# A change to a kernel

A Trainium2 kernel in Tile for eight cores. Each change is traced through the code before it is run; then its result is given, and at the end why.

## The inputs

From the reference program:

~~~python
kernel_name = 'mk_macaron_d1_jaxref_r8_93d57e'
_drawn_inputs = setup_float32
def setup_float32(seed: int=0):
    np.random.seed(seed)
    _w = jnp.asarray
    def _L0_attn_setup():
        import jax, jax.numpy as jnp
        import numpy as np
        B, L, IN_DIM = (4, 256, 128)
        H, D = (16, 64)
        OUT_DIM = 128
        key = jax.random.key(0)
        k1, k2, k3 = jax.random.split(key, 3)
        inputs = jax.random.normal(k1, (B, L, IN_DIM), dtype=jnp.float32)
        W_qkv = jax.random.normal(k2, (IN_DIM, 3 * H * D), dtype=jnp.float32) * IN_DIM ** (-0.5)
        W_out = jax.random.normal(k3, (H * D, OUT_DIM), dtype=jnp.float32) * (H * D) ** (-0.5)
        return {'inputs': inputs, 'W_qkv': W_qkv, 'W_out': W_out}
    _L0_attn_in = _L0_attn_setup()
    def _L0_ffn_setup():
        import jax, jax.numpy as jnp
        import numpy as np
        E, K = (8, 4)
        B, S, D = (4, 128, 128)
        H = D * 2 * 4 // 3
        def _swiglu(u, w1, w2, w3):
            h = jnp.einsum('...d,hd->...h', u, w1)
            v = jnp.einsum('...d,hd->...h', u, w2)
            return jnp.einsum('...h,dh->...d', jax.nn.sigmoid(h) * h * v, w3)
        key = jax.random.key(0)
        ks = jax.random.split(key, 9)
        std = 0.02
        return {'x': jax.random.normal(ks[0], (B, S, D), jnp.float32), 'Wg': jax.random.normal(ks[1], (E, D), jnp.float32) * std, 'routing_bias': jnp.zeros((E,), jnp.float32), 'W1': jax.random.normal(ks[2], (E, H, D), jnp.float32) * std, 'W2': jax.random.normal(ks[3], (E, H, D), jnp.float32) * std, 'W3': jax.random.normal(ks[4], (E, D, H), jnp.float32) * std, 'Ws1': jax.random.normal(ks[5], (H, D), jnp.float32) * std, 'Ws2': jax.random.normal(ks[6], (H, D), jnp.float32) * std, 'Ws3': jax.random.normal(ks[7], (D, H), jnp.float32) * std}
    _L0_ffn_in = _L0_ffn_setup()
    _d = {'L0_attn_inputs': _L0_attn_in['inputs'], 'L0_attn_W_qkv': _L0_attn_in['W_qkv'], 'L0_attn_W_out': _L0_attn_in['W_out'], 'L0_ffn_Wg': _L0_ffn_in['Wg'], 'L0_ffn_routing_bias': _L0_ffn_in['routing_bias'], 'L0_ffn_W1': _L0_ffn_in['W1'], 'L0_ffn_W2': _L0_ffn_in['W2'], 'L0_ffn_W3': _L0_ffn_in['W3'], 'L0_ffn_Ws1': _L0_ffn_in['Ws1'], 'L0_ffn_Ws2': _L0_ffn_in['Ws2'], 'L0_ffn_Ws3': _L0_ffn_in['Ws3']}
    _x0 = _d['L0_attn_inputs']
    _d['L0_attn_inputs'] = jax.random.normal(jax.random.fold_in(jax.random.key(0), 1), (4, 512, 128), dtype=_x0.dtype)
    del _x0
    return _d
def setup_float32(seed=0):
    import zlib
    import numpy as np
    out = dict(_drawn_inputs(seed))
    spreads = {'L0_ffn_routing_bias': (0.0, 0.8)}
    factors = {'L0_ffn_Wg': 8.0,
     'L0_ffn_W1': 8.0,
     'L0_ffn_W2': 8.0,
     'L0_ffn_W3': 8.0,
     'L0_ffn_Ws1': 6.105,
     'L0_ffn_Ws2': 6.013,
     'L0_ffn_Ws3': 6.045}
    for name, (base, spread) in spreads.items():
        noise = np.random.default_rng([zlib.crc32(name.encode()), seed]).standard_normal(out[name].shape)
        drawn = base * np.exp(spread * noise) if base else spread * noise
        out[name] = jnp.asarray(drawn.astype(out[name].dtype))
    for name, factor in factors.items():
        out[name] = (out[name] * factor).astype(out[name].dtype)
    return out
def setup_inputs():
    return {k: jnp.asarray(v).astype(jnp.bfloat16) for k, v in setup_float32(0).items()}
~~~

## The kernel

This version passes the check below. Lines that stand in the diff are not repeated here, as marked.

~~~python
import numpy as np
import concourse.bass as bass
import concourse.tile as tile
from concourse import mybir
from concourse.masks import make_identity
from concourse.libnrt import PhysicalAddress, get_dma_mask_from_physical
F32, BF16 = mybir.dt.float32, mybir.dt.bfloat16
# ... lines 8 to 327 stand in the diff
~~~

## The check

Each version is built for the chip and then run in the instruction-level simulator with its race detector on. The run must end, and the outputs must be finite and agree with the reference within bounds. A version can fail by a data race, a semaphore race, a deadlock, NaN or inf, wrong values, a read of memory that it has not written, or a refusal by the build. The simulator fills memory that was never written with NaN and refuses most reads of bytes that still belong to an earlier tile. Tile gives a tile its slot at its first write; tiles of one tag take their slots in the order in which the code first writes them, while other ready work may be reordered; a deadlock over slots is found when the kernel is built.

## Change 1, to the kernel above

~~~diff
--- before.py
+++ after.py
@@ -8,320 +8,468 @@
 ACT = mybir.ActivationFunctionType
 ALU = mybir.AluOpType
 AX = mybir.AxisListType
+ENG = mybir.EngineType
 GROUP = [list(range(8))]
 H = 341
 C = 114
-W1O, W2O, W3O, WTOT = 0, 342, 684, 684 + 384
+W3O, WP = 2 * C, 2 * C + 128
 def input_shard_spec():
     every = ("core_a", "core_b", "hbm")
     return {
-        "L0_attn_inputs": (("core_a", "core_b"), None, None),
+        "L0_attn_inputs": (("core_a", "core_b"), "hbm", None),
         "L0_attn_W_out": ("hbm", None),
         "L0_ffn_W1": (every, None, None),
         "L0_ffn_W2": (every, None, None),
         "L0_ffn_W3": (every, None, None),
     }
 def mask_table():
-    out = np.zeros((2, 128, 128), np.float32)
-    i = np.arange(64)
-    for h in range(2):
-        tok = np.concatenate([64 * h + i, 64 * (1 - h) + i])
-        out[h] = (tok[:, None] <= tok[None, :]).astype(np.float32)
-    return out
+    tok = np.concatenate([np.arange(0, 128, 2), np.arange(1, 128, 2)])
+    return (tok[:, None] <= tok[None, :]).astype(np.float32)
 def kernel(tc, ins, outs):
     nc = tc.nc
     ins = {k: v[tuple(slice(None) for _ in v.shape)] for k, v in ins.items()}
     out = outs[0][:, :, :]
     with (
         tc.sbuf_pool(name="const", bufs=1) as const,
-        tc.sbuf_pool(name="work", bufs=1) as work,
         tc.sbuf_pool(name="roll", bufs=2) as roll,
+        tc.psum_pool(name="ps", bufs=1) as ps,
     ):
-        every = const.tile([128, 8, WTOT], BF16, name="every")
-        xrecv = const.tile([128, 256], BF16, name="xrecv")
-        yrecv = const.tile([128, 256], BF16, name="yrecv")
-        orecv = const.tile([128, 8, 256], BF16, name="orecv")
+        k = Kernel()
+        k.tc, k.nc, k.ins, k.out, k.const, k.roll, k.ps = tc, nc, ins, out, const, roll, ps
+        k.every = [const.tile([128, 8, WP], BF16, name=f"every{c}") for c in range(3)]
+        k.xrecv = const.tile([128, 256], BF16, name="xrecv")
+        k.yrecv = const.tile([128, 256], BF16, name="yrecv")
+        k.orecv = const.tile([128, 8, 256], BF16, name="orecv")
         with tc.collective(
             replica_groups=GROUP,
-            shared_outs=[every[:], xrecv[:], yrecv[:], orecv[:]],
-            sems=4,
+            shared_outs=[e[:] for e in k.every] + [k.xrecv[:], k.yrecv[:], k.orecv[:]],
+            sems=6,
         ) as cc:
-            s_w, s_x, s_y, s_o = cc.sems
-            body(tc, nc, ins, out, const, work, roll, cc, every, xrecv, yrecv, orecv, s_w, s_x, s_y, s_o)
-def pair_send(tc, cc, dst, src, sem):
-    for arm in tc.SwitchCoreId([mybir.EngineType.Pool], n=128):
-        me = arm.pa.phys
-        to = PhysicalAddress.from_phys(me ^ 1)
-        mask = get_dma_mask_from_physical(me, me ^ 1)
-        cc.remote_dma(dst, src, remote_sem=sem, pid=to.pnc, routing_id=to.rid, dma_engine_mask=mask)
-    cc.wait_inc(sem, 16, acquire=[dst])
-def body(tc, nc, ins, out, const, work, roll, cc, every, xrecv, yrecv, orecv, s_w, s_x, s_y, s_o):
-    ident = const.tile([128, 128], BF16, name="ident")
-    make_identity(nc, ident[:])
-    eps = const.tile([128, 1], F32, name="eps")
-    nc.vector.memset(eps[:], 1e-5)
-    pid = nc.gpsimd.partition_id()
-    half = nc.gpsimd.snap(pid % 2)
-    x0 = const.tile([128, 2, 128], BF16, name="x0")
-    xv = ins["L0_attn_inputs"][0].rearrange("(t pb two p) d -> two pb p t d", t=2, pb=2, two=2, p=64)
-    for pb in range(2):
-        nc.gpsimd.dma_start(
-            out=x0[pb * 64:(pb + 1) * 64, :, :],
-            in_=xv[bass.ds(half, 1), pb].rearrange("o p t d -> (o p) t d"),
-        )
-    def load_ffn(w1, w2, w3, tag):
-        raw = []
-        for nm, w, eng in (("a", w1, nc.sync), ("b", w2, nc.scalar)):
-            r = const.tile([128, 3, 128], BF16, name=f"raw{nm}{tag}")
-            nc.vector.memset(r[64:96, 2, :], 0.0)
-            eng.dma_start(out=r[:, 0:2, :], in_=w[0:256, :].rearrange("(c p) d -> p c d", p=128))
-            eng.dma_start(out=r[0:85, 2, :], in_=w[256:341, :])
-            raw.append(r)
-        r = const.tile([128, 342], BF16, name=f"rawc{tag}")
-        nc.vector.memset(r[:, 340:342], 0.0)
-        nc.sync.dma_start(out=r[:, 0:341], in_=w3)
-        raw.append(r)
-        return raw
-    raw_e = load_ffn(ins["L0_ffn_W1"][0], ins["L0_ffn_W2"][0], ins["L0_ffn_W3"][0], "e")
-    raw_s = load_ffn(ins["L0_ffn_Ws1"], ins["L0_ffn_Ws2"], ins["L0_ffn_Ws3"], "s")
-    wg = const.tile([8, 128], BF16, name="wg")
-    nc.scalar.dma_start(out=wg[:], in_=ins["L0_ffn_Wg"])
-    biasb = const.tile([128, 8], BF16, name="biasb")
-    nc.scalar.dma_start(out=biasb[:], in_=ins["L0_ffn_routing_bias"].unsqueeze(0).to_broadcast([128, 8]))
-    wqkv = const.tile([128, 3, 512], BF16, name="wqkv")
-    wv = ins["L0_attn_W_qkv"].rearrange("d (t two c) -> two d t c", t=3, two=2)
-    nc.gpsimd.dma_start(out=wqkv[:], in_=wv[bass.ds(half, 1)].rearrange("o d t c -> (o d) t c"))
-    mask = const.tile([128, 128], BF16, name="mask")
-    table = nc.inline_tensor(mask_table().astype(mybir.dt.np(BF16)), name="causal_table")
-    nc.gpsimd.dma_start(out=mask[:], in_=table[:, :, :][bass.ds(half, 1)].rearrange("o k q -> (o k) q"))
-    wo = const.tile([128, 4, 128], BF16, name="wo")
-    nc.sync.dma_start(out=wo[:], in_=ins["L0_attn_W_out"].rearrange("(c p) d -> p c d", p=128))
-    vaug = const.tile([128, 4, 8, 65], BF16, name="vaug")
-    nc.gpsimd.memset(vaug[:, :, :, 64:65], 1.0)
-    mine = const.tile([128, WTOT], BF16, name="mine")
-    shared = const.tile([128, WTOT], BF16, name="shared")
-    wgT = const.tile([128, 8], BF16, name="wgT")
-    nc.gpsimd.memset(mine[:, W3O:], 0.0)
-    def prep(raw, dst, psum):
-        pa = psum.tile([128, 2, 342], BF16, name="pa")
-        for i in range(2):
-            for c, n in enumerate((128, 128, 86)):
-                nc.tensor.transpose(pa[:, i, c * 128:c * 128 + n], raw[i][0:n, c, :], ident[0:n, 0:n])
-        pb = psum.tile([128, 3, 128], BF16, name="pb")
-        for c in range(3):
-            nc.tensor.transpose(pb[0:C, c, :], raw[2][:, c * C:(c + 1) * C], ident[:])
-        nc.vector.tensor_copy(dst[:, 0:684], pa[:].rearrange("p i n -> p (i n)"))
-        nc.scalar.copy(dst[0:C, W3O:], pb[0:C].rearrange("p c n -> p (c n)"))
-    with tc.psum_pool(name="ps0", bufs=1) as ps0:
-        prep(raw_e, mine, ps0)
-        inc_w = cc.remote_dma_broadcast_einops(
-            every[:], mine[:], remote_sem=s_w, repeat="R p f -> S p R f")
-        cc.wait_inc(s_w, inc_w, acquire=[every[:]])
-        prep(raw_s, shared, ps0)
-        pg = ps0.tile([128, 8], BF16, name="pg")
-        nc.tensor.transpose(pg[:], wg[:], ident[0:8, 0:8])
-        nc.vector.tensor_copy(wgT[:], pg[:])
-    def layernorm(x, tag):
-        st = work.tile([128, 2, 6], F32, name=f"st{tag}")
-        mv = work.tile([128, 2, 2], F32, name=f"mv{tag}")
-        rs = work.tile([128, 2], F32, name=f"rs{tag}")
-        xn = work.tile([128, 2, 128], BF16, name=f"xn{tag}")
+            k.cc = cc
+            k.s_w, (k.s_x, k.s_y, k.s_o) = cc.sems[0:3], cc.sems[3:6]
+            with tc.manual_schedule(engines={ENG.PE, ENG.Activation, ENG.DVE, ENG.Pool, ENG.SP}):
+                k.run()
+class Kernel:
+    def bank(self, name, dt=F32):
+        return self.ps.tile([128, 512], dt, name=name, bufs={"A": 4, "B": 2, "C": 2}[name])
+    def pair_send(self, dst, src, sem):
+        for arm in self.tc.SwitchCoreId([ENG.Pool], n=128):
+            me = arm.pa.phys
+            to = PhysicalAddress.from_phys(me ^ 1)
+            mask = get_dma_mask_from_physical(me, me ^ 1)
+            self.cc.remote_dma(dst, src, remote_sem=sem, pid=to.pnc, routing_id=to.rid, dma_engine_mask=mask)
+        self.cc.wait_inc(sem, 16, acquire=[dst])
+    def ln_stats(self, x, tag):
+        nc, const = self.nc, self.const
+        st = const.tile([128, 2, 6], F32, name=f"st{tag}")
+        mv = const.tile([128, 2, 2], F32, name=f"mv{tag}")
+        rs = const.tile([128, 2], F32, name=f"rs{tag}")
         for t in range(2):
             nc.vector.bn_stats(out=st[:, t, :], in_=x[:, t, :])
+        for t in range(2):
             nc.vector.bn_aggr(out=mv[:, t, :], in_=st[:, t, :])
-        nc.scalar.activation(out=rs[:], in_=mv[:, :, 1], func=ACT.Sqrt, bias=eps[:])
-        nc.vector.reciprocal(out=rs[:], in_=rs[:])
+        nc.scalar.activation(out=rs[:], in_=mv[:, :, 1], func=ACT.Ln, bias=self.eps[:])
+        nc.scalar.activation(out=rs[:], in_=rs[:], func=ACT.Exp, scale=-0.5)
+        return mv, rs
+    def ln_apply(self, x, mv, rs, tag):
+        nc = self.nc
+        xn = self.const.tile([128, 2, 128], BF16, name=f"xn{tag}")
+        pt = self.bank("B", BF16)
         for t in range(2):
             nc.vector.tensor_scalar(
                 out=xn[:, t, :], in0=x[:, t, :], scalar1=mv[:, t, 0:1], scalar2=rs[:, t:t + 1],
                 op0=ALU.subtract, op1=ALU.mult)
-        return xn
-    def ffn(x, xout, tag):
-        xn = layernorm(x, tag)
-        with (
-            tc.psum_pool(name=f"pm{tag}", bufs=1) as pm,
-            tc.psum_pool(name=f"p1{tag}", bufs=2) as p1,
-            tc.psum_pool(name=f"p2{tag}", bufs=2) as p2,
-        ):
-            xT = work.tile([128, 256], BF16, name=f"xT{tag}")
-            pt = pm.tile([128, 256], BF16, name="misc")
-            for t in range(2):
-                nc.tensor.transpose(pt[:, t * 128:(t + 1) * 128], xn[:, t, :], ident[:])
-            nc.vector.tensor_copy(xT[:], pt[:])
-            gp = pm.tile([128, 2, 8], F32, name="misc")
-            for t in range(2):
-                nc.tensor.matmul(gp[:, t, :], lhsT=xT[:, t * 128:(t + 1) * 128], rhs=wgT[:], start=True, stop=True)
-            gate = work.tile([128, 2, 8], F32, name=f"gate{tag}")
+            nc.tensor.transpose(pt[:, t * 128:(t + 1) * 128], xn[:, t, :], self.ident[:])
+        return pt
+    def gate(self, xT, tag):
+        nc, const = self.nc, self.const
+        gp = self.bank("B")
+        for t in range(2):
+            nc.tensor.matmul(gp[:, t * 8:t * 8 + 8], lhsT=xT[:, t * 128:(t + 1) * 128], rhs=self.wgT[:],
+                             start=True, stop=True)
+        gate = const.tile([128, 2, 8], F32, name=f"gate{tag}")
+        nc.vector.tensor_tensor(
+            out=gate[:], in0=gp[:, 0:16].rearrange("p (t e) -> p t e", t=2),
+            in1=self.biasb[:].unsqueeze(1).to_broadcast([128, 2, 8]), op=ALU.add)
+        top = const.tile([128, 2, 8], F32, name=f"top{tag}")
+        ex = const.tile([128, 2, 8], F32, name=f"ex{tag}")
+        sel = const.tile([128, 2, 8], F32, name=f"sel{tag}")
+        for t in range(2):
+            nc.vector.max(out=top[:, t, :], in_=gate[:, t, :])
+        nc.vector.tensor_tensor(
+            out=ex[:], in0=gate[:], in1=top[:, :, 0:1].to_broadcast([128, 2, 8]), op=ALU.subtract)
+        th = const.tile([128, 2, 8], F32, name=f"th{tag}")
+        den = const.tile([128, 2, 8], F32, name=f"den{tag}")
+        nc.scalar.activation(out=th[:], in_=ex[:], func=ACT.Tanh, scale=0.5)
+        nc.vector.tensor_tensor(
+            out=sel[:], in0=gate[:], in1=top[:, :, 3:4].to_broadcast([128, 2, 8]), op=ALU.is_ge)
+        nc.vector.tensor_scalar(out=den[:], in0=th[:], scalar1=-1.0, scalar2=1.0, op0=ALU.mult, op1=ALU.add)
+        nc.vector.reciprocal(out=den[:], in_=den[:])
+        nc.vector.scalar_tensor_tensor(
+            out=ex[:], in0=th[:], scalar=1.0, in1=den[:], op0=ALU.add, op1=ALU.mult)
+        nc.vector.tensor_tensor(out=sel[:], in0=sel[:], in1=ex[:], op=ALU.mult)
+        tot = const.tile([128, 2], F32, name=f"tot{tag}")
+        nc.vector.tensor_reduce(out=tot[:], in_=sel[:], axis=AX.X, op=ALU.add)
+        nc.vector.reciprocal(out=tot[:], in_=tot[:])
+        return sel, tot
+    def wsl(self, e, c, lo, n, rows=128):
+        return self.shared[0:rows, c, lo:lo + n] if e < 0 else self.every[c][0:rows, e, lo:lo + n]
+    def h1(self, unit, xT):
+        h = self.bank("A")
+        for i, (e, c) in enumerate(unit):
+            self.nc.tensor.matmul(h[0:C, i * 256:(i + 1) * 256], lhsT=self.wsl(e, c, 0, C), rhs=xT[:],
+                                  start=True, stop=True)
+        n = len(unit) * 256
+        s = self.roll.tile([128, 512], BF16, name="s", bufs=4)
+        self.nc.scalar.activation(out=s[0:C, 0:n], in_=h[0:C, 0:n], func=ACT.Silu)
+        return s
+    def h2(self, unit, s, rhs):
+        h = self.bank("B")
+        for i, (e, c) in enumerate(unit):
+            self.nc.tensor.matmul(h[0:C, i * 256:(i + 1) * 256], lhsT=self.wsl(e, c, C, C), rhs=rhs(e),
+                                  start=True, stop=True)
+        n = len(unit) * 256
+        g = self.roll.tile([128, 512], BF16, name="g", bufs=4)
+        self.nc.vector.tensor_tensor(out=g[0:C, 0:n], in0=s[0:C, 0:n], in1=h[0:C, 0:n], op=ALU.mult)
+        return g
+    def w3(self, acc, g, i, e, c, first, last):
+        for t in range(2):
+            self.nc.tensor.matmul(
+                acc[:, t * 128:(t + 1) * 128], lhsT=g[0:C, i * 256 + t * 128:i * 256 + (t + 1) * 128],
+                rhs=self.wsl(e, c, W3O, 128, C), start=(first and t == 0), stop=last, skip_group_check=True)
+    def run(self):
+        nc, tc, cc, ins, const, roll = self.nc, self.tc, self.cc, self.ins, self.const, self.roll
+        nc.scalar.preload_act_table_set("natural_log_exp_and_others")
+        raw1 = {}
+        raw3 = {}
+        for s in "es":
+            for m in "12":
+                raw1[s + m] = const.tile([128, 3, 128], BF16, name=f"raw{s}{m}")
+                nc.vector.memset(raw1[s + m][96:128, 2, :], 0.0)
+            raw3[s] = const.tile([128, 3 * C], BF16, name=f"raw{s}3")
+            nc.vector.memset(raw3[s][:, 340:342], 0.0)
+        mine = [const.tile([128, WP], BF16, name=f"mine{c}") for c in range(3)]
+        for c in range(3):
+            nc.vector.memset(mine[c][96:128, W3O:], 0.0)
+        self.eps = const.tile([128, 1], F32, name="eps")
+        nc.vector.memset(self.eps[:], 1e-5)
+        def load_a(eng, key, w):
+            eng.dma_start(out=raw1[key][0:C, 0:2, :], in_=w[0:2 * C, :].rearrange("(c p) d -> p c d", p=C))
+        def load_b(eng, key, w):
+            eng.dma_start(out=raw1[key][0:C - 1, 2, :], in_=w[2 * C:H, :])
+        x0 = const.tile([128, 2, 128], BF16, name="x0")
+        load_a(nc.sync, "e1", ins["L0_ffn_W1"][0])
+        load_a(nc.scalar, "e2", ins["L0_ffn_W2"][0])
+        nc.sync.dma_start(out=raw3["e"][:, 0:H], in_=ins["L0_ffn_W3"][0])
+        nc.scalar.dma_start(out=x0[:], in_=ins["L0_attn_inputs"][0].rearrange("(p t) d -> p t d", t=2))
+        load_b(nc.sync, "e1", ins["L0_ffn_W1"][0])
+        load_b(nc.scalar, "e2", ins["L0_ffn_W2"][0])
+        load_a(nc.sync, "s1", ins["L0_ffn_Ws1"])
+        load_a(nc.sync, "s2", ins["L0_ffn_Ws2"])
+        nc.sync.dma_start(out=raw3["s"][:, 0:H], in_=ins["L0_ffn_Ws3"])
+        load_b(nc.sync, "s1", ins["L0_ffn_Ws1"])
+        load_b(nc.sync, "s2", ins["L0_ffn_Ws2"])
+        self.ident = ident = const.tile([128, 128], BF16, name="ident")
+        make_identity(nc, ident[:])
+        wg = const.tile([8, 128], BF16, name="wg")
+        nc.gpsimd.dma_start(out=wg[:], in_=ins["L0_ffn_Wg"])
+        self.biasb = const.tile([128, 8], BF16, name="biasb")
+        nc.gpsimd.dma_start(
+            out=self.biasb[:], in_=ins["L0_ffn_routing_bias"].unsqueeze(0).to_broadcast([128, 8]))
+        pid = nc.gpsimd.partition_id()
+        half = nc.gpsimd.snap(pid % 2)
+        pidv = nc.vector.partition_id()
+        halfv = nc.vector.snap(pidv % 2)
+        wqkv = const.tile([128, 3, 512], BF16, name="wqkv")
+        wv = ins["L0_attn_W_qkv"].rearrange("d (t two c) -> two d t c", t=3, two=2)
+        nc.gpsimd.dma_start(out=wqkv[:], in_=wv[bass.ds(half, 1)].rearrange("o d t c -> (o d) t c"))
+        mask = const.tile([128, 128], BF16, name="mask")
+        table = nc.inline_tensor(mask_table().astype(mybir.dt.np(BF16)), name="causal_table")
+        nc.sync.dma_start(out=mask[:], in_=table[:, :])
+        wo = const.tile([128, 4, 128], BF16, name="wo")
+        nc.sync.dma_start(out=wo[:], in_=ins["L0_attn_W_out"].rearrange("(c p) d -> p c d", p=128))
+        vaug = const.tile([128, 4, 8, 65], BF16, name="vaug")
+        self.shared = shared = const.tile([128, 3, WP], BF16, name="shared")
+        self.wgT = const.tile([128, 8], BF16, name="wgT")
+        def prep(s, c, dst):
+            pa = self.bank("A", BF16)
+            n = C if c < 2 else C
+            nc.tensor.transpose(pa[:, 0:n], raw1[s + "1"][0:n, c, :], ident[0:n, 0:n])
+            nc.tensor.transpose(pa[:, C:C + n], raw1[s + "2"][0:n, c, :], ident[0:n, 0:n])
+            pb = self.bank("C", BF16)
+            nc.tensor.transpose(pb[0:C, 0:128], raw3[s][:, c * C:(c + 1) * C], ident[:])
+            nc.vector.tensor_copy(dst[:, 0:W3O], pa[:, 0:W3O])
+            nc.scalar.copy(dst[0:C, W3O:], pb[0:C, 0:128])
+        def gather(c):
+            inc = cc.remote_dma_broadcast_einops(
+                self.every[c][:], mine[c][:], remote_sem=self.s_w[c], repeat="R p f -> S p R f")
+            return inc
+        incs = [0, 0, 0]
+        prep("e", 0, mine[0])
+        incs[0] = gather(0)
+        mv, rs = self.ln_stats(x0, "a")
+        prep("e", 1, mine[1])
+        incs[1] = gather(1)
+        pt = self.ln_apply(x0, mv, rs, "a")
+        prep("e", 2, mine[2])
+        incs[2] = gather(2)
+        xT = const.tile([128, 256], BF16, name="xTa")
+        nc.vector.tensor_copy(xT[:], pt[:, 0:256])
+        nc.gpsimd.memset(vaug[:, :, :, 64:65], 1.0)
+        for c in range(3):
+            cc.wait_inc(self.s_w[c], incs[c], acquire=[self.every[c][:]])
+        nc.scalar.preload_act_table_set("silu_and_others")
+        pg = self.bank("C", BF16)
+        nc.tensor.transpose(pg[:, 0:8], wg[:], ident[0:8, 0:8])
+        nc.vector.tensor_copy(self.wgT[:], pg[:, 0:8])
+        sel, tot = self.gate(xT, "a")
+        wt = const.tile([128, 2, 8], BF16, name="wta")
+        nc.vector.tensor_tensor(
+            out=wt[:], in0=sel[:], in1=tot[:].unsqueeze(2).to_broadcast([128, 2, 8]), op=ALU.mult)
+        for c in range(3):
+            prep("s", c, shared[:, c, :])
+        x1 = const.tile([128, 2, 128], F32, name="x1")
+        xw = const.tile([128, 8, 256], BF16, name="xw")
+        units = [[(-1, 0), (-1, 1)], [(-1, 2)]]
+        units += [[(e, c), (e + 1, c)] for c in range(3) for e in range(0, 8, 2)]
+        nu = len(units)
+        def rhs(e):
+            return xT[:] if e < 0 else xw[:, e, :]
+        acc = self.bank("C")
+        S, G = {}, {}
+        S[0] = self.h1(units[0], xT)
+        G[0] = self.h2(units[0], S[0], rhs)
+        S[1] = self.h1(units[1], xT)
+        G[1] = self.h2(units[1], S[1], rhs)
+        wqT, wkT = self.prep_g1(wqkv)
+        self.prep_g2(wqT, wkT)
+        S[2] = self.h1(units[2], xT)
+        def scale_x(e2):
+            pw = self.bank("B")
+            for i in range(2):
+                for t in range(2):
+                    nc.tensor.matmul(
+                        pw[:, i * 256 + t * 128:i * 256 + (t + 1) * 128],
+                        lhsT=wt[:, t, 2 * e2 + i:2 * e2 + i + 1].to_broadcast([128, 128]),
+                        rhs=ident[:], start=True, stop=True)
+            wb = roll.tile([128, 512], BF16, name="wb")
+            nc.scalar.copy(wb[:], pw[:])
             nc.vector.tensor_tensor(
-                out=gate[:], in0=gp[:], in1=biasb[:].unsqueeze(1).to_broadcast([128, 2, 8]), op=ALU.add)
-            top = work.tile([128, 2, 8], F32, name=f"top{tag}")
-            ex = work.tile([128, 2, 8], F32, name=f"ex{tag}")
-            sel = work.tile([128, 2, 8], F32, name=f"sel{tag}")
-            for t in range(2):
-                nc.vector.max(out=top[:, t, :], in_=gate[:, t, :])
-            nc.vector.tensor_tensor(
-                out=ex[:], in0=gate[:], in1=top[:, :, 0:1].to_broadcast([128, 2, 8]), op=ALU.subtract)
-            th = work.tile([128, 2, 8], F32, name=f"th{tag}")
-            den = work.tile([128, 2, 8], F32, name=f"den{tag}")
-            nc.scalar.activation(out=th[:], in_=ex[:], func=ACT.Tanh, scale=0.5)
-            nc.vector.tensor_scalar(out=den[:], in0=th[:], scalar1=-1.0, scalar2=1.0, op0=ALU.mult, op1=ALU.add)
-            nc.vector.reciprocal(out=den[:], in_=den[:])
-            nc.vector.scalar_tensor_tensor(
-                out=ex[:], in0=th[:], scalar=1.0, in1=den[:], op0=ALU.add, op1=ALU.mult)
-            nc.vector.tensor_tensor(
-                out=sel[:], in0=gate[:], in1=top[:, :, 3:4].to_broadcast([128, 2, 8]), op=ALU.is_ge)
-            nc.vector.tensor_tensor(out=sel[:], in0=sel[:], in1=ex[:], op=ALU.mult)
-            tot = work.tile([128, 2], F32, name=f"tot{tag}")
-            nc.vector.tensor_reduce(out=tot[:], in_=sel[:], axis=AX.X, op=ALU.add)
-            nc.vector.reciprocal(out=tot[:], in_=tot[:])
-            wt = work.tile([128, 2, 8], BF16, name=f"wt{tag}")
-            nc.vector.tensor_tensor(
-                out=wt[:], in0=sel[:], in1=tot[:].unsqueeze(2).to_broadcast([128, 2, 8]), op=ALU.mult)
-            xw = work.tile([128, 8, 256], BF16, name=f"xw{tag}")
-            for e2 in range(4):
-                pw = p2.tile([128, 2, 256], F32, name="p2")
-                for i in range(2):
-                    for t in range(2):
-                        nc.tensor.matmul(
-                            pw[:, i, t * 128:(t + 1) * 128],
-                            lhsT=wt[:, t, 2 * e2 + i:2 * e2 + i + 1].to_broadcast([128, 128]),
-                            rhs=ident[:], start=True, stop=True)
+                out=xw[:, 2 * e2:2 * e2 + 2, :], in0=wb[:].rearrange("p (e n) -> p e n", e=2),
+                in1=xT[:].unsqueeze(1).to_broadcast([128, 2, 256]), op=ALU.mult)
+        scale_x(0)
+        scale_x(1)
+        for u in range(2, nu + 2):
+            if u + 1 < nu:
+                S[u + 1] = self.h1(units[u + 1], xT)
+            if u < nu:
+                G[u] = self.h2(units[u], S[u], rhs)
+            if u in (2, 3):
+                scale_x(u)
+            v = u - 2
+            for i, (e, c) in enumerate(units[v]):
+                self.w3(acc, G[v], i, e, c, first=(v == 0 and i == 0), last=(v == nu - 1 and i == len(units[v]) - 1))
+        nc.scalar.preload_act_table_set("natural_log_exp_and_others")
+        nc.vector.scalar_tensor_tensor(
+            out=x1[:], in0=acc[:, 0:256].rearrange("p (t d) -> p t d", t=2), scalar=0.5, in1=x0[:],
+            op0=ALU.mult, op1=ALU.add)
+        mv, rs = self.ln_stats(x1, "b")
+        pt = self.ln_apply(x1, mv, rs, "b")
+        xall = const.tile([128, 512], BF16, name="xall")
+        xsend = const.tile([128, 256], BF16, name="xsend")
+        nc.vector.tensor_copy(
+            xsend[:].rearrange("p (j t q) -> p t j q", j=2, t=2),
+            pt[:, 0:256].rearrange("p (t j q) -> p t j q", t=2, j=2))
+        self.pair_send(self.xrecv[:], xsend[:], self.s_x)
+        nc.vector.tensor_copy(xall[:, bass.ds(halfv * 256, 256)], xsend[:])
+        nc.vector.tensor_copy(xall[:, bass.ds(256 - halfv * 256, 256)], self.xrecv[:])
+        uT = const.tile([128, 8, 512], BF16, name="uT")
+        onorm = const.tile([128, 4, 512], BF16, name="onorm")
+        oT = const.tile([128, 4, 4, 128], BF16, name="oT")
+        def u_mm(h, split=False):
+            p = self.bank("B")
+            nc.tensor.matmul(p[:], lhsT=self.G[:, h, :], rhs=xall[:], start=True, stop=True)
+            if split:
+                nc.scalar.copy(uT[:, h, 0:256], p[:, 0:256])
+                nc.vector.tensor_copy(uT[:, h, 256:512], p[:, 256:512])
+            else:
+                nc.vector.tensor_copy(uT[:, h, :], p[:])
+        def v_mm(b, eng):
+            p = self.bank("C")
+            nc.tensor.matmul(p[:], lhsT=xall[:, b * 128:(b + 1) * 128], rhs=wqkv[:, 2, :], start=True, stop=True)
+            dst, src = vaug[:, b, :, 0:64], p[:].rearrange("p (h f) -> p h f", h=8)
+            (nc.scalar.copy if eng == "a" else nc.vector.tensor_copy)(dst, src)
+        def unit(k):
+            a, j = 2 * (k // 5), k % 5
+            return {
+                0: [(a, 0, 0, 0)],
+                1: [(a, 1, 0, 1), (a, 3, 384, 3)],
+                2: [(a, 2, 0, 2), (a + 1, 2, 256, 2)],
+                3: [(a + 1, 0, 0, 0)],
+                4: [(a + 1, 1, 0, 1), (a + 1, 3, 384, 3)],
+            }[j]
+        P = {}
+        def scores(k):
+            s = self.bank("A")
+            for h, b, lo, t0 in unit(k):
+                w = 512 - 128 * t0
+                nc.tensor.matmul(s[:, lo:lo + w], lhsT=xall[:, b * 128:(b + 1) * 128], rhs=uT[:, h, 128 * t0:],
+                                 start=True, stop=True, skip_group_check=True)
+            p = roll.tile([128, 512], BF16, name="P", bufs=5)
+            nc.scalar.activation(out=p[:], in_=s[:], func=ACT.Exp, scale=0.125)
+            j = k % 5
+            if j in (0, 3):
+                nc.vector.tensor_tensor(out=p[:, 0:128], in0=p[:, 0:128], in1=mask[:], op=ALU.mult)
+            else:
+                pv = p[:].rearrange("p (j n) -> p j n", n=128)
+                d = pv[:, 0:4:3, :] if j != 2 else pv[:, 0:4:2, :]
+                eng = nc.vector if j == 2 else nc.gpsimd
+                eng.tensor_tensor(out=d, in0=d, in1=mask[:].unsqueeze(1).to_broadcast([128, 2, 128]), op=ALU.mult)
+            P[k] = p
+        O = {}
+        def pv_mm(k):
+            for h, b, lo, t0 in unit(k):
+                if h not in O:
+                    O[h] = self.bank("C")
+                    first = True
+                else:
+                    first = False
+                o = O[h][:, 0:260].rearrange("p (t f) -> p t f", t=4)
+                for t in range(t0, 4):
+                    nc.tensor.matmul(
+                        o[:, t, :], lhsT=P[k][:, lo + (t - t0) * 128:lo + (t - t0 + 1) * 128], rhs=vaug[:, b, h, :],
+                        start=(first and t == t0), stop=True, skip_group_check=True)
+            if k % 5 in (2, 4):
+                h = unit(k)[0][0]
+                o = O[h][:, 0:260].rearrange("p (t f) -> p t f", t=4)
+                r = roll.tile([128, 4], F32, name="r")
+                nc.vector.reciprocal(out=r[:], in_=o[:, :, 64])
                 nc.vector.tensor_tensor(
-                    out=xw[:, 2 * e2:2 * e2 + 2, :], in0=pw[:],
-                    in1=xT[:].unsqueeze(1).to_broadcast([128, 2, 256]), op=ALU.mult)
-            chunks = [(e, c) for e in range(-1, 8) for c in range(3)]
-            def wsl(e, lo, n, rows=128):
-                return shared[0:rows, lo:lo + n] if e < 0 else every[0:rows, e, lo:lo + n]
-            acc = pm.tile([128, 2, 128], F32, name="acc")
-            for k0 in range(0, 27, 4):
-                grp = chunks[k0:k0 + 4]
-                n = len(grp)
-                h1 = p1.tile([128, 4, 256], F32, name="h1")
-                for i, (e, c) in enumerate(grp):
-                    nc.tensor.matmul(h1[0:C, i, :], lhsT=wsl(e, W1O + c * C, C), rhs=xT[:], start=True, stop=True)
-                s = roll.tile([128, 4, 256], BF16, name="s", bufs=3)
-                nc.scalar.activation(out=s[0:C, 0:n, :], in_=h1[0:C, 0:n, :], func=ACT.Silu)
-                g = roll.tile([128, 4, 256], BF16, name="g", bufs=3)
-                for j in range(0, n, 2):
-                    m = min(2, n - j)
-                    h2 = p2.tile([128, 2, 256], F32, name="p2")
-                    for i in range(j, j + m):
-                        e, c = grp[i]
-                        nc.tensor.matmul(
-                            h2[0:C, i - j, :], lhsT=wsl(e, W2O + c * C, C),
-                            rhs=(xT[:] if e < 0 else xw[:, e, :]), start=True, stop=True)
-                    nc.vector.tensor_tensor(
-                        out=g[0:C, j:j + m, :], in0=s[0:C, j:j + m, :], in1=h2[0:C, 0:m, :], op=ALU.mult)
-                for i, (e, c) in enumerate(grp):
-                    k = k0 + i
-                    for t in range(2):
-                        nc.tensor.matmul(
-                            acc[:, t, :], lhsT=g[0:C, i, t * 128:(t + 1) * 128],
-                            rhs=wsl(e, W3O + c * 128, 128, C),
-                            start=(k == 0 and t == 0), stop=(k == 26), skip_group_check=True)
-            nc.vector.scalar_tensor_tensor(
-                out=xout[:], in0=acc[:], scalar=0.5, in1=x[:], op0=ALU.mult, op1=ALU.add)
-    x1 = work.tile([128, 2, 128], F32, name="x1")
-    ffn(x0, x1, "a")
-    x2 = work.tile([128, 2, 128], F32, name="x2")
-    xn = layernorm(x1, "b")
-    xall = work.tile([128, 4, 2, 64], BF16, name="xall")
-    xsend = work.tile([128, 256], BF16, name="xsend")
-    qT = work.tile([128, 4, 512], BF16, name="qT")
-    kT = work.tile([128, 4, 512], BF16, name="kT")
-    with tc.psum_pool(name="pq", bufs=1) as pq:
-        pt = pq.tile([128, 256], BF16, name="ptb")
-        for t in range(2):
-            nc.tensor.transpose(pt[:, t * 128:(t + 1) * 128], xn[:, t, :], ident[:])
-        nc.vector.tensor_copy(xsend[:], pt[:])
-        nc.scalar.copy(xall[:, :, 0, :], pt[:].rearrange("p (b i) -> p b i", b=4))
-        pair_send(tc, cc, xrecv[:], xsend[:], s_x)
-        nc.vector.tensor_copy(xall[:, :, 1, :], xrecv[:].rearrange("p (b i) -> p b i", b=4))
-        xflat = xall[:].rearrange("p b w i -> p (b w i)")
-        n = 0
-        def evac(dst, src):
-            nonlocal n
-            (nc.vector.tensor_copy if n % 2 else nc.scalar.copy)(dst, src)
-            n += 1
-        for c in range(4):
-            for which, dst in ((0, qT), (1, kT)):
-                p = pq.tile([128, 512], F32, name="pq", bufs=6)
-                nc.tensor.matmul(p[:], lhsT=wqkv[:, which, c * 128:(c + 1) * 128], rhs=xflat, start=True, stop=True)
-                evac(dst[:, c, :], p[:])
-            p = pq.tile([128, 512], F32, name="pq", bufs=6)
-            nc.tensor.matmul(
-                p[:], lhsT=xall[:, c].rearrange("p w i -> p (w i)"), rhs=wqkv[:, 2, :], start=True, stop=True)
-            evac(vaug[:, c, :, 0:64], p[:].rearrange("p (h f) -> p h f", h=8))
-    onorm = work.tile([128, 4, 512], BF16, name="onorm")
-    oT = work.tile([128, 4, 512], BF16, name="oT")
-    OFF = (0, 512, 1024, 896)
-    with (
-        tc.psum_pool(name="psS", bufs=2) as psS,
-        tc.psum_pool(name="psO", bufs=2) as psO,
-    ):
-        for h in range(8):
-            c, a = h // 2, (h % 2) * 64
-            S = psS.tile([128, 1536], F32, name="S")
-            for b in range(4):
-                w = 512 - 128 * b
+                    out=onorm[:, :, h * 64:(h + 1) * 64], in0=o[:, :, 0:64],
+                    in1=r[:].unsqueeze(2).to_broadcast([128, 4, 64]), op=ALU.mult)
+        def o_turn(c):
+            p = self.bank("B", BF16)
+            for t in range(4):
+                nc.tensor.transpose(p[:, t * 128:(t + 1) * 128], onorm[:, t, c * 128:(c + 1) * 128], ident[:])
+            for s in range(2):
+                nc.vector.tensor_copy(
+                    oT[:, c, 2 * s:2 * s + 2, :].rearrange("p t (j q) -> p j t q", j=2),
+                    p[:, s * 256:(s + 1) * 256].rearrange("p (j t q) -> p j t q", j=2, t=2))
+        def y_mm(y, c):
+            for st in range(4):
                 nc.tensor.matmul(
-                    S[:, OFF[b]:OFF[b] + w], lhsT=kT[a:a + 64, c, b * 128:(b + 1) * 128],
-                    rhs=qT[a:a + 64, c, b * 128:512], start=True, stop=True, skip_group_check=True)
-            P = roll.tile([128, 1280], BF16, name="P", bufs=3)
-            nc.scalar.activation(out=P[:], in_=S[:, 0:1280], func=ACT.Exp, scale=0.125)
-            mb = mask[:].unsqueeze(1).to_broadcast([128, 2, 128])
-            d1 = P[:, 0:1024].rearrange("p (j n) -> p j n", j=2)[:, :, 0:128]
-            nc.vector.tensor_tensor(out=d1, in0=d1, in1=mb, op=ALU.mult)
-            d2 = P[:, 896:1152].rearrange("p (j n) -> p j n", j=2)
-            nc.gpsimd.tensor_tensor(out=d2, in0=d2, in1=mb, op=ALU.mult)
-            o = psO.tile([128, 4, 65], F32, name="o")
-            for t in range(4):
-                for b in range(t + 1):
-                    lo = OFF[b] + (t - b) * 128
-                    nc.tensor.matmul(
-                        o[:, t, :], lhsT=P[:, lo:lo + 128], rhs=vaug[:, b, h, :],
-                        start=(b == 0), stop=(b == t), skip_group_check=True)
-            r = roll.tile([128, 4], F32, name="r")
-            nc.vector.reciprocal(out=r[:], in_=o[:, :, 64])
-            nc.vector.tensor_tensor(
-                out=onorm[:, :, h * 64:(h + 1) * 64], in0=o[:, :, 0:64],
-                in1=r[:].unsqueeze(2).to_broadcast([128, 4, 64]), op=ALU.mult)
-    with tc.psum_pool(name="psY", bufs=1) as psY:
-        for c in range(4):
-            pt = psY.tile([128, 512], BF16, name="pto", bufs=2)
-            for t in range(4):
-                nc.tensor.transpose(pt[:, t * 128:(t + 1) * 128], onorm[:, t, c * 128:(c + 1) * 128], ident[:])
-            nc.vector.tensor_copy(
-                oT[:, c, :].rearrange("p (w b i) -> p w b i", w=2, b=4),
-                pt[:].rearrange("p (b w i) -> p w b i", w=2, b=4))
-        oTv = oT[:].rearrange("p c (w u i) -> p c w u i", w=2, u=2)
-        ysend = work.tile([128, 256], BF16, name="ysend")
-        x1y = work.tile([128, 2, 128], F32, name="x1y")
-        for who in (1, 0):
-            y = psY.tile([128, 2, 128], F32, name="y", bufs=2)
-            for u in range(2):
-                for c in range(4):
-                    nc.tensor.matmul(
-                        y[:, u, :], lhsT=oTv[:, c, who, u, :], rhs=wo[:, c, :],
-                        start=(c == 0), stop=(c == 3), skip_group_check=True)
-            if who:
-                nc.vector.tensor_copy(ysend[:], y[:].rearrange("p u d -> p (u d)"))
-                pair_send(tc, cc, yrecv[:], ysend[:], s_y)
+                    y[:, st * 128:(st + 1) * 128], lhsT=oT[:, c, st, :], rhs=wo[:, c, :],
+                    start=(c == 0 and st == 0), stop=(c == 3), skip_group_check=True)
+        u_mm(0, split=True)
+        u_mm(1, split=True)
+        scores(0)
+        scores(1)
+        v_mm(0, "v")
+        v_mm(1, "v")
+        scores(2)
+        v_mm(2, "v")
+        v_mm(3, "v")
+        u_mm(2)
+        y = None
+        for k in range(3, 24):
+            if k < 20:
+                scores(k)
+            if k - 3 < 20:
+                pv_mm(k - 3)
+            if k in (3, 6, 8, 11, 13):
+                u_mm({3: 3, 6: 4, 8: 5, 11: 6, 13: 7}[k])
+            if k in (10, 15, 20):
+                o_turn({10: 0, 15: 1, 20: 2}[k])
+            if k == 21:
+                y = self.bank("A")
+                for c in range(3):
+                    y_mm(y, c)
+        o_turn(3)
+        y_mm(y, 3)
+        ysend = const.tile([128, 256], BF16, name="ysend")
+        x1y = const.tile([128, 2, 128], F32, name="x1y")
+        x2 = const.tile([128, 2, 128], F32, name="x2")
+        nc.vector.tensor_copy(ysend[:], y[:, bass.ds(256 - halfv * 256, 256)])
+        self.pair_send(self.yrecv[:], ysend[:], self.s_y)
+        nc.vector.tensor_tensor(
+            out=x1y[:].rearrange("p t d -> p (t d)"), in0=y[:, bass.ds(halfv * 256, 256)],
+            in1=x1[:].rearrange("p t d -> p (t d)"), op=ALU.add)
+        nc.vector.tensor_tensor(
+            out=x2[:], in0=x1y[:], in1=self.yrecv[:].rearrange("p (t d) -> p t d", t=2), op=ALU.add)
+        mv, rs = self.ln_stats(x2, "c")
+        nc.scalar.preload_act_table_set("silu_and_others")
+        pt = self.ln_apply(x2, mv, rs, "c")
+        xT2 = const.tile([128, 256], BF16, name="xTc")
+        nc.vector.tensor_copy(xT2[:], pt[:, 0:256])
+        chunks = [(e, c) for e in range(-1, 8) for c in range(3)]
+        units = [chunks[i:i + 2] for i in range(0, 27, 2)]
+        nu = len(units)
+        def rhs2(e):
+            return xT2[:]
+        ysum = const.tile([128, 2, 128], F32, name="ysum")
+        xo = const.tile([128, 2, 128], BF16, name="xo")
+        w2 = const.tile([128, 2, 8], F32, name="wtc")
+        accs = {}
+        def finish(e):
+            a = accs[e][:, 0:256].rearrange("p (t d) -> p t d", t=2)
+            if e < 0:
+                nc.vector.scalar_tensor_tensor(
+                    out=ysum[:], in0=a, scalar=0.5, in1=x2[:], op0=ALU.mult, op1=ALU.add)
+            elif e < 6:
+                wy = roll.tile([128, 2, 128], F32, name="wy", bufs=3)
+                for t in range(2):
+                    nc.scalar.activation(out=wy[:, t, :], in_=a[:, t, :], func=ACT.Copy, scale=w2[:, t, e:e + 1])
+                nc.gpsimd.tensor_tensor(out=ysum[:], in0=ysum[:], in1=wy[:], op=ALU.add)
             else:
-                nc.vector.tensor_tensor(out=x1y[:], in0=y[:], in1=x1[:], op=ALU.add)
-        nc.vector.tensor_tensor(
-            out=x2[:], in0=x1y[:], in1=yrecv[:].rearrange("p (u d) -> p u d", u=2), op=ALU.add)
-    xo = work.tile([128, 2, 128], BF16, name="xo")
-    ffn(x2, xo, "c")
-    inc_o = cc.remote_dma_broadcast_einops(
-        orecv[:], xo[:].rearrange("p t d -> p (t d)"), remote_sem=s_o, repeat="R p f -> S p R f")
-    cc.wait_inc(s_o, inc_o, acquire=[orecv[:]])
-    ov = out.rearrange("g (t pb two p) d -> two pb p g t d", t=2, pb=2, two=2, p=64)
-    rv = orecv[:].rearrange("p (g two) (t d) -> p two g t d", two=2, t=2)
-    i = 0
-    for two in range(2):
-        for pb in range(2):
-            for t in range(2):
-                (nc.sync if i % 2 else nc.scalar).dma_start(
-                    out=ov[two, pb, :, :, t, :], in_=rv[pb * 64:(pb + 1) * 64, two, :, t, :])
-                i += 1
+                dst = xo if e == 7 else ysum
+                for t in range(2):
+                    nc.vector.scalar_tensor_tensor(
+                        out=dst[:, t, :], in0=a[:, t, :], scalar=w2[:, t, e:e + 1], in1=ysum[:, t, :],
+                        op0=ALU.mult, op1=ALU.add)
+        S, G = {}, {}
+        S[0] = self.h1(units[0], xT2)
+        sel, tot = self.gate(xT2, "c")
+        nc.vector.tensor_scalar(out=tot[:], in0=tot[:], scalar1=0.5, scalar2=None, op0=ALU.mult)
+        nc.vector.tensor_tensor(
+            out=w2[:], in0=sel[:], in1=tot[:].unsqueeze(2).to_broadcast([128, 2, 8]), op=ALU.mult)
+        for u in range(0, nu + 2):
+            if u + 1 < nu:
+                S[u + 1] = self.h1(units[u + 1], xT2)
+            if u < nu:
+                G[u] = self.h2(units[u], S[u], rhs2)
+            v = u - 2
+            if v >= 0:
+                for i, (e, c) in enumerate(units[v]):
+                    if c == 0:
+                        accs[e] = self.bank("C")
+                    self.w3(accs[e], G[v], i, e, c, first=(c == 0), last=(c == 2))
+                    if c == 2:
+                        finish(e)
+        inc_o = cc.remote_dma_broadcast_einops(
+            self.orecv[:], xo[:].rearrange("p t d -> p (t d)"), remote_sem=self.s_o, repeat="R p f -> S p R f")
+        cc.wait_inc(self.s_o, inc_o, acquire=[self.orecv[:]])
+        ov = self.out.rearrange("g (two p t) d -> p (g two) (t d)", two=2, t=2)
+        nc.sync.dma_start(out=ov[:, 0:4, :], in_=self.orecv[:, 0:4, :])
+        nc.scalar.dma_start(out=ov[:, 4:8, :], in_=self.orecv[:, 4:8, :])
+    def prep_g1(self, wqkv):
+        nc = self.nc
+        res = []
+        for m in range(2):
+            p = self.bank("A", BF16)
+            for c in range(4):
+                nc.tensor.transpose(p[:, c * 128:(c + 1) * 128], wqkv[:, m, c * 128:(c + 1) * 128], self.ident[:])
+            w = self.const.tile([128, 4, 128], BF16, name=f"wT{m}")
+            (nc.scalar.copy if m else nc.vector.tensor_copy)(w[:].rearrange("p c d -> p (c d)"), p[:])
+            res.append(w)
+        return res
+    def prep_g2(self, wqT, wkT):
+        nc = self.nc
+        self.G = self.const.tile([128, 8, 128], BF16, name="G")
+        for a in range(2):
+            p = self.bank("A")
+            for c in range(4):
+                nc.tensor.matmul(
+                    p[:, c * 128:(c + 1) * 128], lhsT=wqT[a * 64:(a + 1) * 64, c, :],
+                    rhs=wkT[a * 64:(a + 1) * 64, c, :], start=True, stop=True, skip_group_check=True)
+            dst = self.G[:, a:8:2, :]
+            (nc.scalar.copy if a else nc.vector.tensor_copy)(dst, p[:].rearrange("p (c d) -> p c d", c=4))
~~~

### Trace

1. The hunks, in order.
 - Weights become three tiles `every0..2` of [128, 8, 356] with their own semaphores; `sems` goes from 4 to 6.
 - The input is split over `hbm` in sequence, and `mask_table` is one 128x128 table.
 - PSUM becomes one pool: tags A (4), B (2), C (2). `manual_schedule` covers five engines.
 - LayerNorm uses `Ln`/`Exp`. Loads are cut by 114 rows.
 - FFN "a" runs over pairs of chunks. Attention uses `G` = Wq Wk^T and units of 512 columns.
 - `y` is one bank with register offsets. FFN "c" weights its outputs after W3. Output DMAs change.

2. Are all bytes of `mine[c]` written before the broadcast? `dst[:, 0:W3O]` gets 228 columns on 128 partitions. `dst[0:C, W3O:]` fills partitions 0-113, and the memset of `[96:128, W3O:]` left zeros on 114-127. For the raw tiles, `load_a` fills 114 rows of c=0 and 1. `load_b` fills rows 0-112 of c=2, and row 113 is zero from the memset at 96. `raw3` has columns 0-340 by DMA and 341 by memset. The transposes read `0:114` and `c*C:(c+1)*C`, up to 342. All covered. `shared` rows 114-127 of W3 stay unwritten, but `wsl(e, c, W3O, 128, C)` reads only 114.

3. PSUM transposes: `pa[:, 0:114]` and `pa[:, 114:228]` start at bytes 0 and 228, both multiples of 4, with even counts. The Trainium skill's PSUM page says 2-byte transposes write whole word pairs, so each lands in its own place.

4. Can bank slots deadlock when the order is fixed? Eight one-bank slots equal the eight banks.
 - A: each `h1`, `pa` and `s` is read right after its matmuls.
 - B: `pt` of "a" is held across `prep("e", 2)`, which uses only A and C.
 - C: `acc` is first written at u=2, after the preps and `pg` were evacuated, and no other C tile is written until `x1` reads it.
 - In attention, k=2 writes O[0] and O[1]. O[0] is normalised at k=2 and O[1] at k=4, so O[2] at k=5 and O[3] at k=7 find freed slots.
 - In FFN "c", accs[e+2] comes after `finish(e)`.
 Every release has its readers earlier in the code.

5. Rolling tiles. `P` has 5 slots; `scores(k)` with `pv_mm(k-3)` keeps 4 live. `g` has 4: at u=2, G[0], G[1], G[2] are live before w3 of G[0]; at u=4 the new tile replaces none, and u=5 needs G[1], consumed at u=3. `s` needs two live of four.

6. Order of producers in FFN "a". units[2], [3] use experts 0-3, and `scale_x(0)`, `scale_x(1)` precede the loop. units[4] reads xw 4,5, written at u=2; units[5] reads 6,7, written at u=3. The last trip, u=15 with nu=14, takes v=13 with `last`. Each is ahead of its reader.

7. Accumulation flags. `w3` starts only at t=0 of the first chunk; t=1 finds its bits cleared over the bank and overwrites, as the PSUM page states for a start with M=128. In `pv_mm`, head a starts at t=0 of unit 0. Head a+1 starts in unit 2 at t=2, then t=3 overwrites; unit 3 overwrites t=0,1 and adds to t=2,3; unit 4 adds b=1 (t 1-3) and b=3 (t 3). Every causal pair is counted once. `y_mm` starts at c=0, st=0 only, and st 1-3 overwrite.

8. Do tokens still line up? `x0` holds token 2p+t. `xsend` regroups to (j t q) with p=64j+q, so block j holds tokens 128j+2q+t, evens then odds, which is `mask_table`. `xall` gets the own half at `halfv*256` and the peer's at `256 - halfv*256`, so blocks are in global order and the block-triangular units are right. `o_turn` maps block 2s+j, position (t q), to `oT[.., 2s+t, j*64+q]`, so `y` column group s*256+t*128 is the local x layout for half s. The peer half is sent, the own half added to `x1`. Output "g (two p t) d" against rank 2g+two agrees.

9. The score algebra: `G[d1,d2]` is the sum over f of Wq[d1,f] Wk[d2,f]. `uT` contracts d1, the scores contract d2, giving keys by queries. Slot `a:8:2` with c gives head 2c+a, matching the v columns. Diagonal masks: j=1 slices 0 and 3 (lo 0, 384), j=2 slices 0 and 2 (lo 0, 256). `Exp` reads 512 columns and each unit fills 512: 512, 384+128, 256+256.

10. Are `uT` and `onorm` ready? Head 3 is needed at k=7, made at 3; 4 at 10, made at 6; 5 at 12, made at 8; 6 at 15, made at 11; 7 at 17, made at 13. `o_turn(0)` at 10 follows pv 4 at trip 7; (1) at 15 follows trip 12; (2) at 20 follows trip 17; (3) follows trip 22.

11. Bank conflict in `u_mm(..., split=True)`? `nc.scalar.copy(uT[:, h, 0:256], p[:, 0:256])` and the vector copy read one bank from two engines, which the PSUM page calls a collision even for disjoint columns. Tile tracks same-bank accesses by two engines within a tensor and serialises them; `manual_schedule` names engines for order, and nothing printed removes dependency tracking. This closes on that tracking.

12. Semaphores. Each of three broadcasts has its own semaphore and one wait for its own `incs[c]`; `s_x`, `s_y` get 16 from the peer once each, `s_o` one broadcast. No semaphore is reused. Pool issues all three sends before the waits, so ranks cannot block each other. `xrecv` and `yrecv` are acquired before the vector reads.

13. Legality. Pool's `tensor_tensor` calls touch only SBUF: `p` masks, and `ysum` with `wy`. No vector instruction has two PSUM inputs: `y` pairs with `x1`, `a` with `ysum`, `gp` with `biasb`. Register offsets on PSUM are reads of fp32. The memsets of `raw1` and `mine` start at 96. Whether every preload name and `SwitchCoreId` under `manual_schedule` are accepted is builder behaviour not shown.

14. Values: `w2` is sel·0.5/tot, and `ysum` starts as 0.5·shared + x2, so the residual factor is kept. Experts add in e order, with e=7 writing `xo`. exp(-0.5·ln(var+eps)) equals the former reciprocal root.

15. No fault was followed to a failure. The riskiest new access is the register-offset pair of writes into `xall`, closed by the complementary offsets `halfv * 256` and `256 - halfv * 256`, both on the vector queue ahead of `u_mm`. The split bank read comes next. The forecast is a pass, with remaining doubt on what the builder accepts.

Verdict before the run: it passes the check (chance of passing: 75 in 100).

### Result

The version passed the check.

## Why change 1 passed

A near version read memory that it had not written, or went out of bounds:

~~~text
concourse.bass_interp.WorkerFailure: Worker process crashed during simulation: 1 (exit code 1), 2 (exit code 1), 4 (exit code 1), 5 (exit code 1), 6 (exit code 1), 7 (exit code 1), 8 (exit code 1)
Worker 1 raised RuntimeError: Attempt to read data for psum tensor C_742 (id: 69) accessed memory that's potentially conflicting with
- C_706 (line 54, id: 62)
(The other workers' errors are in this exception's `raised`, and on stderr.)
~~~

From that version to this one:

~~~diff
--- before.py
+++ after.py
@@ -339,5 +339,5 @@
                     nc.tensor.matmul(
                         o[:, t, :], lhsT=P[k][:, lo + (t - t0) * 128:lo + (t - t0 + 1) * 128], rhs=vaug[:, b, h, :],
-                        start=(first and t == 0), stop=True, skip_group_check=True)
+                        start=(first and t == t0), stop=True, skip_group_check=True)
             if k % 5 in (2, 4):
                 h = unit(k)[0][0]
~~~

The easiest place to break is the first matmul into each odd head's bank in `pv_mm`. `unit(2)` ends with `(a + 1, 2, 256, 2)`, so head a+1 first writes its C bank at `t0` = 2, while head a begins at 0. `start=(first and t == t0)` puts the start flag on t=2. The PSUM page gives the rule: a start clears the written bits of the whole 2 KiB bank over the written quadrants, here all four. So t=3 overwrites, unit 3 overwrites t=0 and 1 and adds to t=2 and 3, and unit 4 adds the rest.

The near version differs only there, with `t == 0`. `first` is true only on the entry that opens the bank, whose `t` runs 2 and 3, so no matmul of that head carried a start. Its first matmul then accumulated where an earlier tile's matmul had left bits set. That is the refused read in the message: `C_742` against `C_706`, two tiles of tag C, likely `O[1]` and an earlier tile in its slot, such as one from `v_mm`. By the PSUM page a chip would add the stale sums without an error (not run).

Even heads were unaffected, since the entry that opens their bank has `t0` = 0.

The trace in hindsight. The forecast was right. Step 7 decided it: "Head a+1 starts in unit 2 at t=2, then t=3 overwrites" is the fact that the near version lacked. Step 5 is false in "at u=4 the new tile replaces none": with four slots `G[4]` takes the slot of `G[0]`, which `w3` consumed at u=2, so the order still holds. Step 12 is false in "Pool issues all three sends before the waits": `cc.wait_inc` executes nothing on Pool by default, and later accesses to the acquired buffers wait. Step 13 left the preload names and `SwitchCoreId` under `manual_schedule` open; the build accepted them. Step 11 rested on Tile's dependency tracking under `manual_schedule`; the detector reported no conflict. Step 15 ranked the `xall` writes above the start flag.

To carry over. When a change lets several accumulation regions share one PSUM bank and reorders their first writes, check for each bank that the matmul issued first carries the start flag, even where its loop does not begin at 0.
